# A change to a kernel

A Trainium2 kernel in raw Bass. Each change is traced through the code before it is run; then its result is given, and at the end why.

## The inputs

The reference program's inputs, by name, type and shape:

~~~text
x: float32 [8, 128, 256]
ctx_2048: float32 [8, 128, 256]
mask_SxS2_bc0: bool [128, 128]
mask_BxS2_bk0: bool [8, 128]
g_xattn: float32 [1]
g_ffn: float32 [1]
L0_xattn_Wq: float32 [256, 256]
L0_xattn_bq: float32 [256]
L0_xattn_Wk: float32 [64, 256]
L0_xattn_bk: float32 [64]
L0_xattn_Wv: float32 [64, 256]
L0_xattn_bv: float32 [64]
L0_xattn_Wo: float32 [256, 256]
L0_xattn_bo: float32 [256]
L0_ffn_router_w: float32 [256, 16]
L0_ffn_gate_w: float32 [16, 256, 96]
L0_ffn_up_w: float32 [16, 256, 96]
L0_ffn_down_w: float32 [16, 96, 256]
~~~

## The kernel

This version passes the check below. Parts that the changes do not touch are left out, as marked.

~~~python
import numpy as np
from contextlib import ExitStack
import concourse.bass as bass
from concourse import mybir
P = 128
NB = 8
L = 128
NT = NB * L
D = 256
DC = D // P
HD = 8
G = 8
R = 4
GH = G // 2
QR = GH * HD
NQ = 2
TH = NT // NQ
TPH = NB // NQ
E = 16
F = 96
EPS = 1e-5
BIG = float(2 ** 100)
SCALE = 1.0 / float(np.sqrt(np.float32(HD)))
VW = 32
KR = 3 * QR + 2 * G
SQ_BANK = (0, 1, 5)
KZ = 3
LEAD = 12
RAMP = (8, 9, 11, 13, 15, 16, 16, 18, 20)
CH = NB * G
FT = E * F // P
UL = 3
WR = 4
CR = 3
GUC = 2 * DC * P
C_ID, C_G, C_IOTA, C_EPS, C_MH, C_E, C_N = 0, 128, 144, 160, 168, 176, 180
# ... lines 37 to 41 left out
ALU = mybir.AluOpType
ACT = mybir.ActivationFunctionType
X = mybir.AxisListType.X
def group_of(i):
    return 2 * (i % 4) + i // 4
# ... lines 47 to 59 left out
def expert_rows():
    e = np.arange(2 * E)[:, None] % E
    return (np.arange(FT * P)[None, :] // F == e).astype(np.bool_)
def build(nc, x, ctx_in, m_qk, m_pad, g_x, g_f, Wq, bq, Wk, bk, Wv, bv, Wo, bo, Rw, Gw, Uw, Dw, consts, pick, out):
    es = ExitStack()
    with es:
        def sb(name, shape, dt=F32):
            return es.enter_context(nc.sbuf_tensor(name, shape, dt))
        def sem(name):
            return es.enter_context(nc.semaphore(name))
# ... lines 70 to 73 left out
        x_sb = sb("x_sb", [P, NB, D])
        xb_sb = sb("xb_sb", [P, NB, D])
        c_sb = sb("c_sb", [P, NB, D])
        xn = sb("xn", [P, NB, D])
# ... lines 78 to 80 left out
        NQW, NKW = DC * D, DC * P
        w_t = sb("w_t", [P, 2 * (NQW + NKW)], F32R)
        wq = [w_t[:, i * NQW:(i + 1) * NQW].rearrange("p (c n) -> p c n", c=DC) for i in range(2)]
        wkv = [w_t[:, 2 * NQW + i * NKW:2 * NQW + (i + 1) * NKW].rearrange("p (c n) -> p c n", c=DC) for i in range(2)]
# ... lines 85 to 89 left out
        NBC = 2 * R + 5
        bperm = sb("bperm", [NBC, P])
        bias = sb("bias", [P, 16])
# ... lines 93 to 107 left out
        gate = sb("gate", [P, 2])
        tg = sb("tg", [P, 2])
        stats = sb("stats", [P, NB, 6])
        mv = sb("mv", [P, NB, 2])
# ... lines 112 to 146 left out
        def gu_view(t, flat):
            return t[:].rearrange(flat)[:, 0:WR * GUC].rearrange("p (s m c f) -> p s m c f", s=WR, m=2, c=DC)
# ... lines 149 to 152 left out
        comb_d = nc.dram_tensor("comb_d", (E, NT), F32).ap()
        bank = [es.enter_context(nc.psum_tensor(f"bank{i}", [P, 512], F32)) for i in range(8)]
        d_cst, d_wkv, d_wq, d_wo, d_ctx, d_x, d_b, d_bo, d_mask, d_gate, d_rw = (
            sem(n) for n in ("d_cst", "d_wkv", "d_wq", "d_wo", "d_ctx", "d_x", "d_b", "d_bo", "d_mask", "d_gate",
                             "d_rw"))
# ... lines 158 to 169 left out
        var_ok = sem("var_ok")
        rstd_ok = sem("rstd_ok")
# ... lines 172 to 190 left out
        max_ok = sem("max_ok")
# ... lines 192 to 195 left out
        o_ok = sem("o_ok")
# ... lines 197 to 199 left out
        tg_ok = sem("tg_ok")
# ... lines 201 to 207 left out
        h_ok = sem("h_ok")
        y_done = sem("y_done")
        fin_ok = sem("fin_ok")
        PHASE_A = [("wkv",), ("cn",), ("xn",), ("wq",), ("bias",), ("kvn",), ("qn", 0), ("qn", 1),
                   ("cf",), ("xf",), ("kv", 0), ("q", 0, 0), ("q", 0, 1), ("MT", 0)]
        FAR_JOBS = [("cf",), ("xf",), ("kv", 0), ("q", 0, 0), ("q", 0, 1)]
        AT_SLOT = {("vn", 0): 0, ("c", 1, 0): 0, ("c", 1, 1): 1, ("kv", 1): 3, ("x", 1, 0): 7, ("x", 1, 1): 8,
                   ("q", 1, 0): 9, ("q", 1, 1): 10, ("wo",): 12, ("vn", 1): 16}
        NORM_SLOT = {}
        for b in range(NB):
# ... lines 218 to 225 left out
        ROUTE = {"SC": (48, 74), "SN": (49, 75), "best": (53, 76), "weights": (55, 77), "CT": (58, 79)}
# ... lines 227 to 229 left out
        ORDER = [(t, h) for h in range(NQ) for t in range(WR)] + [(t, h) for t in range(WR, FT) for h in range(NQ)]
        LASTN = {t: max(n for n, (u, _) in enumerate(ORDER) if u == t) for t in range(FT)}
        GATE_SLOT = {0: 57, 1: 64, 2: 70, 3: 73, 4: 77, 5: 80, 6: 81}
        UP_SLOT = {0: 64, 1: 66, 2: 70, 3: 74, 4: 77, 5: 80, 6: 81}
        SILU_SLOT = {0: 64, 1: 66, 2: 71, 3: 75, 4: 78, 5: 81, 6: 82}
        WEIGH_SLOT = {0: 66, 1: 70, 2: 74, 3: 77, 4: 83}
        DOWN_SLOT = {0: 68, 1: 72, 2: 76, 3: 78}
        SLOTS = 84
        LATER = sorted(AT_SLOT, key=lambda j: AT_SLOT[j])
        JOBS = PHASE_A + LATER
        NA = len(PHASE_A)
# ... lines 241 to 246 left out
        ln = {j: n for n, j in enumerate(j for j in JOBS if j[0] not in ("MT", "q", "kv", "kvn", "qn", "cf", "xf"))}
        def emptied(j):
            if j[0] == "MT":
                return mt_ok, j[1] + 1
            if j in FAR_JOBS:
                return far_lo, FAR_JOBS.index(j) + 1
            if j[0] == "kvn":
                return k_near, 2
            if j[0] == "qn":
                return q_near, 2 * (j[1] + 1)
            if j[0] == "q":
                return q_lo, j[2] + 1
            if j[0] == "kv":
                return k_ok, 2
            return job_lo, ln[j] + 1
        A_BANK = (2, 3, 4, 5, 6, 7, 2, 3, 4, 6, 4, 6, 7, 4)
        BANK = {j: A_BANK[n] if n < NA else 6 + n % 2 for n, j in enumerate(JOBS)}
        def jbank(j):
            return bank[BANK[j]]
        def before(j):
            same = [k for k in JOBS[:jn[j]] if BANK[k] == BANK[j]]
            return same[-1] if same else None
        def added_by_reduction(n):
            return bool(n % 2 and 2 * G <= n < CH - G)
        def issued(s):
            if s < 0:
                return G
            return RAMP[s] if s < len(RAMP) else min(CH, LEAD + s + 1)
        def ahead(s):
            return range(issued(s - 1), issued(s))
        def jobs_at(s):
            return [j for j in LATER if AT_SLOT.get(j) == s]
        def takes_at(s):
            return jobs_at(s - 1)
        def toks(t):
            return slice(t * L, (t + 1) * L)
        def half(h):
            return slice(h * TH, (h + 1) * TH)
        NEAR, FAR = slice(0, 2 * L), slice(2 * L, TH)
        def pieces(t):
            out_, at = [], P * t
            while at < P * (t + 1):
                e = at // F
                n = min((e + 1) * F, P * (t + 1)) - at
                out_.append((e, at - e * F, at - e * F + n, at - P * t))
                at += n
            return out_
        block = es.enter_context(nc.Block())
        @block.sync
        def _(sp):
            sp.dma_start(x_sb[:, 0:2, :], x[0:2].rearrange("b p d -> p b d")).then_inc(d_x0, 16)
            sp.dma_start(c_sb[:, 0:2, :], ctx_in[0:2].rearrange("b p d -> p b d")).then_inc(d_c0, 16)
            sp.dma_start(wq_n[:], Wq.rearrange("(o p) d -> p o d", p=P)).then_inc(d_wq, 16)
            sp.dma_start(mqk_u[:], m_qk).then_inc(d_mask, 16)
            sp.dma_start(x_sb[:, 2:TPH, :], x[2:TPH].rearrange("b p d -> p b d")).then_inc(d_x, 16)
            for hf in range(2):
                sp.dma_start(bperm[hf * R:(hf + 1) * R, 0:QR].rearrange("r (g d) -> r g d", g=GH),
                             bq.rearrange("(h g r d) -> h r g d", h=2, g=GH, r=R)[hf]).then_inc(d_b, 16)
            sp.dma_start(bperm[2 * R:2 * R + 2, 0:QR], bk.rearrange("(h n) -> h n", h=2)).then_inc(d_b, 16)
            for c in range(DC):
                for i in range(2):
                    sp.dma_start(bperm[2 * R + 3 + c:2 * R + 4 + c, 2 * i * QR:2 * (i + 1) * QR].rearrange("a (h g d) -> a h g d", h=2, g=GH),
                                 bq.rearrange("(a h g r d) -> a h g r d", a=1, h=2, g=GH, r=R)[:, :, :, 2 * c + i]).then_inc(d_b, 16)
            sp.dma_start(bperm[2 * R + 2:2 * R + 3, :].rearrange("a (u n) -> a u n", u=2),
                         bv.rearrange("(a n) -> a n", a=1).unsqueeze(1).to_broadcast([1, 2, 64])).then_inc(d_b, 16)
            sp.dma_start(pad_u[:], m_pad.rearrange("(a b) k -> a (b k)", a=1).to_broadcast([P, NB * L])).then_inc(d_mask, 16)
            sp.dma_start(c_sb[:, 2:TPH, :], ctx_in[2:TPH].rearrange("b p d -> p b d")).then_inc(d_ctx, 16)
            sp.dma_start(gate[:, 0:1], g_x.rearrange("(a n) -> a n", a=1).to_broadcast([P, 1])).then_inc(d_gate, 16)
            sp.dma_start(gate[:, 1:2], g_f.rearrange("(a n) -> a n", a=1).to_broadcast([P, 1])).then_inc(d_gate, 16)
            sp.dma_start(bo_b[:], bo.rearrange("(a n) -> a n", a=1).to_broadcast([P, D])).then_inc(d_bo, 16)
            def copy_near(r):
                sp.wait_ge(near_hi, 2 + 2 * (r + 1))
                sp.dma_start(q4[2 * QR:3 * QR, :, r, NEAR].bitcast(F32), q4[0:QR, :, r, NEAR].bitcast(F32)).then_inc(d_qn[r], 16)
            def spread_queries(h):
                at = FAR if h == 0 else slice(0, TH)
                to = slice(h * TH + at.start, h * TH + at.stop)
                sp.wait_ge(job_hi, hn["q", h, DC - 1] + 1)
                for k, qc in ((0, qc_hi[h]), (2, qc_hi[h]), (1, qc_lo[:])):
                    if k == 1:
                        sp.wait_ge(*emptied(("q", h, DC - 1)))
                    for i in range(4):
                        sp.dma_start(q4[k * QR:(k + 1) * QR, i % 2, i // 2::2, to].bitcast(F32),
                                     qc[i * QR:(i + 1) * QR, :, at if k == 1 or h else slice(0, 2 * L)].bitcast(F32)).then_inc(d_qc[h], 16)
            sp.wait_ge(d_x, 16)
            sp.dma_start(x_sb[:, TPH:NB, :], x[TPH:NB].rearrange("b p d -> p b d")).then_inc(d_x, 16)
            sp.wait_ge(d_ctx, 16)
            sp.dma_start(c_sb[:, TPH:NB, :], ctx_in[TPH:NB].rearrange("b p d -> p b d")).then_inc(d_ctx, 16)
            sp.dma_start(wo_n[:], Wo.rearrange("(o p) d -> p o d", p=P)).then_inc(d_wo, 16)
            sp.dma_start(rw_n[:], Rw.rearrange("(c p) e -> p c e", p=P)).then_inc(d_rw, 16)
            for r in range(R):
                copy_near(r)
            sp.wait_ge(job_hi, hn["kv", 0] + 2)
            sp.dma_start(k4[QR:2 * QR, :, FAR].bitcast(F32), k4[0:QR, :, FAR].bitcast(F32)).then_inc(d_kd[0], 16)
            spread_queries(0)
            sp.wait_ge(job_hi, hn["kv", 1] + 2)
            sp.dma_start(k4[QR:2 * QR, :, TH:NT].bitcast(F32), k4[0:QR, :, TH:NT].bitcast(F32)).then_inc(d_kd[1], 16)
            spread_queries(1)
            sp.wait_ge(job_done, jn["c", 1, 1] + 1)
            sp.wait_ge(mask_ok, 2)
            def load_tile(t):
                if t >= WR:
                    sp.wait_ge(wd_ok, t - WR + 1)
                s = t % WR
                for m, W in enumerate((Gw, Uw)):
                    for e, f0, f1, at in pieces(t):
                        sp.dma_start(raw_gu[:, s, m, :, at:at + f1 - f0],
                                     W[e, :, f0:f1].rearrange("(c p) f -> p c f", p=P)).then_inc(d_raw[s], 16)
                sp.dma_start(raw_d[:, s], Dw.rearrange("e f d -> (e f) d")[t * P:(t + 1) * P]).then_inc(d_raw[s], 16)
            def repeat_weights(n):
                t, h = ORDER[n]
                if t == 0:
                    sp.wait_ge(*emptied(("CT", h)))
                    sp.dma_start(comb_d[:, half(h)], comb_t[:, half(h)]).then_inc(d_comb[h], 16)
                    sp.wait_ge(d_comb[h], 16)
                if n >= CR:
                    sp.wait_ge(rep_used, n - CR + 1)
                for e, f0, f1, at in pieces(t):
                    sp.dma_start(c_rep[at:at + f1 - f0, n % CR],
                                 comb_d[e:e + 1, half(h)].to_broadcast([f1 - f0, TH])).then_inc(d_rep[n % CR], 16)
            for t in range(2 * WR):
                load_tile(t)
# ... lines 368 to 371 left out
            for y in range(NB // 2):
                sp.wait_ge(fin_ok, y + 1)
                sp.dma_start(out[2 * y:2 * y + 2].rearrange("b p d -> p b d"), x_sb[:, 2 * y:2 * y + 2]).then_inc(d_out, 16)
            sp.wait_ge(d_out, 16 * (NB // 2))
        rep_count = []
# ... lines 377 to 382 left out
        def _(pool):
            n_own = [0]
            def step(ins):
                n_own[0] += 1
                ins.then_inc(pool_step, 1)
                pool.wait_ge(pool_step, n_own[0])
            def inverse_deviation(k, t0, n):
                pool.wait_ge(var_ok, k + 1)
                step(pool.tensor_tensor(vare[:, t0:t0 + n], mv[:, t0:t0 + n, 1], cst[:, C_EPS:C_EPS + n], ALU.add))
                power = pool.tensor_tensor(rstd[:, t0:t0 + n], vare[:, t0:t0 + n], cst[:, C_MH:C_MH + n], ALU.pow)
                if 1 < k < 3 + NB - 1:
                    step(power)
                    step(pool.tensor_tensor(nmr[:, t0:t0 + n], mv[:, t0:t0 + n, 0], rstd[:, t0:t0 + n], ALU.mult))
                    pool.tensor_scalar(nmr[:, t0:t0 + n], nmr[:, t0:t0 + n], -1.0, None, ALU.mult).then_inc(rstd_ok, 1)
                else:
                    power.then_inc(rstd_ok, 1)
            pool.memset(k4[:].bitcast(F32), 1.0)
            pool.memset(zero[:], 0.0).then_inc(pool_init, 1)
            pool.memset(vz[:], 0.0).then_inc(pool_init, 1)
            pool.wait_ge(d_cst, 16)
            inverse_deviation(0, 0, 2)
            pool.wait_ge(pool_init, 2)
            for sub in range(2):
                pool.memset(vz[:, :, sub::2, 16 * sub + HD:16 * sub + HD + 1], 1.0)
            pool.memset(mt[:].bitcast(F32), 0.0)
            pool.tensor_scalar(ident_w[:, 0:QR], ident[:, 0:QR], 0.0, None, ALU.mult).then_inc(pool_init, 1)
            pool.tensor_scalar(ident_w[:, QR:QR + P], ident, -1.0, None, ALU.mult).then_inc(pool_init, 1)
            pool.tensor_copy(ident_b[:], ident).then_inc(pool_init, 1)
            inverse_deviation(1, 2, 2)
            def separate_keys(b):
                if b >= KZ:
                    pool.wait_ge(st_done, G * (b - KZ + 1))
                s = b % KZ
                for hf in range(2):
                    if b == 0:
                        pool.wait_ge(k_near, hf + 1)
                    if b == 2:
                        pool.wait_ge(*emptied(("kv", 0)))
                    if b in (2, TPH):
                        pool.wait_ge(d_kd[b // TPH], 16)
                    g = slice(GH * hf, GH * (hf + 1))
                    ins = pool.tensor_tensor(
                        kz[0:KR, s, g],
                        k4[0:KR, hf, toks(b)].bitcast(F32).unsqueeze(1).to_broadcast([KR, GH, L]),
                        cst[0:KR, C_G + GH * hf:C_G + GH * (hf + 1)].unsqueeze(2).to_broadcast([KR, GH, L]), ALU.mult)
                    ins.then_inc(kz_ok, 1)
# ... lines 429 to 432 left out
            pool.tensor_tensor(cmask[:, 1:NB], padf[:, L:NB * L].rearrange("p (b k) -> p b k", b=NB - 1),
                               mqk[:].unsqueeze(1).to_broadcast([P, NB - 1, L]), ALU.add).then_inc(mask_ok, 1)
            separate_keys(1)
            separate_keys(2)
            pool.wait_ge(tg_ok, 1)
            pool.wait_ge(d_bo, 16)
            step(pool.tensor_tensor(bo_b[:], bo_b[:], tg[:, 0:1].to_broadcast([P, D]), ALU.mult))
            inverse_deviation(2, TPH, TPH)
            def add_bias(b):
                pool.tensor_tensor(xb_sb[:, b], x_sb[:, b], bo_b[:], ALU.add).then_inc(xb_ok, 1)
            add_bias(0)
            add_bias(1)
            def split_weights(t):
                s = t % WR
                pool.wait_ge(d_raw[s], raw_count[t])
                if t == 0:
                    pool.wait_ge(job_done, jn["kv", 1] + 1)
                    pool.wait_ge(d_qc[1], 16 * 3 * 4)
                gu = raw_gu[:, s]
                if t >= WR:
                    pool.wait_ge(u_done, LASTN[t - WR] + 1)
                step(pool.tensor_tensor(w_gu[0][:, s], gu, zero[:].unsqueeze(2).unsqueeze(3).to_broadcast([P, 2, DC, P]), ALU.add))
                pool.tensor_tensor(w_gu[1][:, s], gu, w_gu[0][:, s].bitcast(F32), ALU.subtract).then_inc(w_ok, 1)
                if t >= WR:
                    pool.wait_ge(y_done, 2 * (LASTN[t - WR] + 1))
                step(pool.tensor_tensor(w_d[0][:, s], raw_d[:, s], zero[:].to_broadcast([P, D]), ALU.add))
                pool.tensor_tensor(w_d[1][:, s], raw_d[:, s], w_d[0][:, s].bitcast(F32), ALU.subtract).then_inc(wd_ok, 1)
            def second_over_first(h):
                t4 = slice(h * TPH, (h + 1) * TPH)
                pool.wait_ge(dif_ok, h + 1)
                pool.tensor_tensor(e2[:, t4], cst[:, C_E:C_E + TPH], dif[:, t4], ALU.pow).then_inc(e2_ok, 1)
            for b in range(NB):
                if b + KZ < NB:
                    if b + KZ == TPH:
                        pool.wait_ge(*emptied(("kv", 1)))
                    separate_keys(b + KZ)
                if b == 1:
# ... lines 470 to 474 left out
                    split_weights(b - 2)
                if b == TPH + 1:
                    second_over_first(0)
                inverse_deviation(3 + b, b, 1)
            second_over_first(1)
            pool.wait_ge(comb_ok, NQ)
            for t in range(WR, FT):
                split_weights(t)
        @block.scalar
        def _(sc):
            sc.dma_start(cst[:], consts).then_inc(d_cst, 16)
            sc.dma_start(wkv_n[0:64, :], Wk).then_inc(d_wkv, 16)
            sc.dma_start(wkv_n[64:128, :], Wv).then_inc(d_wkv, 16)
            def high(j):
                sc.wait_ge(job_done, jn[j] + 1)
                ps, k = jbank(j), j[0]
                if k == "wkv":
                    ins = nc.scalar.copy(wkv[0], ps[:, 0:NKW].rearrange("p (c n) -> p c n", c=DC))
                elif k == "wq":
                    for c in range(DC):
                        ins = nc.scalar.copy(wq[0][:, c].rearrange("p (r g d) -> p r g d", r=R, g=G),
                                             ps[:, c * D:(c + 1) * D].rearrange("p (g r d) -> p r g d", g=G, r=R))
                elif k == "wo":
                    ins = nc.scalar.copy(wo[0][:], ps[:].rearrange("p (c n) -> p c n", c=DC))
                elif k in ("cn", "xn", "cf", "xf"):
                    ins = nc.scalar.copy((cT if k[0] == "c" else xT)[0][:, :, NEAR if k[1] == "n" else FAR],
                                         ps[:].rearrange("p (c n) -> p c n", c=DC))
                elif k in ("c", "x"):
                    ins = nc.scalar.copy((cT if k == "c" else xT)[0][:, j[2], half(j[1])], ps[:])
                elif k == "kv":
                    to, at = (FAR, FAR) if j[1] == 0 else (half(1), slice(0, TH))
                    for hf in range(2):
                        ins = nc.scalar.activation(k4[0:QR, hf, to], ps[QR * hf:QR * (hf + 1), at],
                                                   ACT.Identity, bias=bias[QR * hf:QR * (hf + 1), 2 * R + hf:2 * R + hf + 1])
                        if hf == 0:
                            ins.then_inc(job_hi, 1)
                elif k == "q":
                    at = FAR if j[1] == 0 else slice(0, TH)
                    ins = nc.scalar.activation(qc_hi[j[1]][:, j[2]], ps[:, at], ACT.Identity,
                                               bias=bias[:, 2 * R + 3 + j[2]:2 * R + 4 + j[2]])
                elif k == "MT":
                    for r in range(R):
                        src = ps[r * P // R:r * P // R + 2 * G, 0:L].unsqueeze(1).to_broadcast([2 * G, 2, L])
                        ins = nc.scalar.copy(q4[3 * QR:KR, :, r, toks(j[1])], src)
                    ins.then_inc(mt_ok, 1)
                    return
                elif k == "AT":
                    if j[1]:
                        sc.wait_ge(job_done, jn["WO", j[1] - 1] + 1)
                    ins = nc.scalar.copy(aT[0][:], ps[:, 0:D].rearrange("p (c q) -> p c q", c=DC))
                elif k == "YT":
                    ins = nc.scalar.copy(xT[0][:, :, toks(j[1])], ps[:, 0:D].rearrange("p (c q) -> p c q", c=DC))
                ins.then_inc(job_hi, 1)
            def far_low(j):
                sc.wait_ge(far_sub, FAR_JOBS.index(j) + 1)
                ps, k = jbank(j), j[0]
                if k in ("cf", "xf"):
                    ins = nc.scalar.copy((cT if k == "cf" else xT)[1][:, :, FAR], ps[:].rearrange("p (c n) -> p c n", c=DC))
                elif k == "kv":
                    nc.scalar.activation(k4[2 * QR:3 * QR, 0, FAR], ps[0:QR, FAR], ACT.Identity, bias=bias[0:QR, 2 * R:2 * R + 1])
                    ins = nc.scalar.activation(k4[2 * QR:3 * QR, 1, FAR], ps[QR:2 * QR, FAR], ACT.Identity,
                                               bias=bias[QR:2 * QR, 2 * R + 1:2 * R + 2])
                else:
                    ins = nc.scalar.activation(qc_lo[:, j[2], FAR], ps[:, FAR], ACT.Identity,
                                               bias=bias[:, 2 * R + 3 + j[2]:2 * R + 4 + j[2]])
                ins.then_inc(far_lo, 1)
            def keys_near_high():
                for hf in range(2):
                    nc.scalar.activation(k4[0:QR, hf, NEAR], jbank(("kvn",))[QR * hf:QR * (hf + 1), NEAR],
                                         ACT.Identity, bias=bias[QR * hf:QR * (hf + 1), 2 * R + hf:2 * R + hf + 1]).then_inc(near_hi, 1)
            def queries_near_high(c):
                sc.wait_ge(job_done, jn["qn", c] + 1)
                for i in range(4):
                    hf, r, src = i % 2, 2 * c + i // 2, QR * i
                    nc.scalar.activation(q4[0:QR, hf, r, NEAR], jbank(("qn", c))[src:src + QR, NEAR], ACT.Identity,
                                         bias=bias[src:src + QR, hf * R + r:hf * R + r + 1]).then_inc(near_hi, 1)
            def take_values(j, to, at):
                nc.scalar.activation(vT[64:128, to], jbank(j)[64:128, at], ACT.Identity,
                                     bias=bias[64:128, 2 * R + 2:2 * R + 3]).then_inc(v_ok, 1)
            for j in PHASE_A[0:4]:
                high(j)
            sc.wait_ge(d_gate, 32)
            nc.scalar.activation(tg[:], gate[:], ACT.Tanh).then_inc(tg_ok, 1)
            sc.wait_ge(*emptied(("bias",)))
            sc.wait_ge(pool_init, 1)
            sc.wait_ge(job_done, jn["kvn",] + 1)
            keys_near_high()
            queries_near_high(0)
            take_values(("kvn",), NEAR, NEAR)
            queries_near_high(1)
            high(("cf",))
            high(("xf",))
            far_low(("cf",))
            far_low(("xf",))
            high(("kv", 0))
            take_values(("kv", 0), FAR, FAR)
            high(("q", 0, 0))
            far_low(("kv", 0))
            high(("q", 0, 1))
            far_low(("q", 0, 0))
            high(("MT", 0))
            far_low(("q", 0, 1))
            def copy_o(b):
                sc.wait_ge(pv_done, 2 * b + 2)
                if b:
                    sc.wait_ge(job_done, jn["TO", b - 1] + 1)
                nc.scalar.copy(o_sb[:], bank[4][:]).then_inc(o_ok, 1)
            def normalise(k, t):
                sc.wait_ge(rstd_ok, k + 1)
                nc.scalar.activation(xn[:, t], x_sb[:, t], ACT.Identity, bias=nmr[:, t:t + 1], scale=rstd[:, t:t + 1]).then_inc(xn_ok, 1)
            def silu(n):
                sc.wait_ge(g_done, n + 1)
                if n >= 2:
                    sc.wait_ge(u_free, n - 1)
                nc.scalar.activation(act_g[:, n % 2], bank[0][:], ACT.Silu).then_inc(a_ok, 1)
            for s in range(SLOTS):
# ... lines 591 to 595 left out
                if s < CH:
                    b, i = s // G, s % G
                    sc.wait_ge(st_done, s + 1)
                    if b and i % 4 == 0:
                        sc.wait_ge(pv_done, 2 * (b - 1) + i // 4 + 1)
                    nc.scalar.activation(pT[:, i // 4, i % 4, :], bank[2 + s % 2][:], ACT.Exp,
                                         scale=SCALE).then_inc(p_done, 1)
                if s == SILU_SLOT[0]:
                    silu(0)
                if s % G == 1 and G < s < CH + G:
                    copy_o(s // G - 1)
                if s in (4, 5):
                    for t in (2 * s - 4, 2 * s - 3):
                        normalise(2, t)
                for b in range(NB - 1):
                    if s == NORM_SLOT[b]:
                        if b == 0:
                            sc.wait_ge(d_qc[0], 16 * 3 * 4)
                        normalise(3 + b, b)
                for n, at in SILU_SLOT.items():
                    if n and s == at:
                        silu(n)
# ... lines 618 to 620 left out
        def _(ve):
            n_own = [0]
            def own(ins):
                n_own[0] += 1
                return ins.then_inc(vec, 1)
            def settle():
                ve.wait_ge(vec, n_own[0])
            def statistics(t0, n):
                for t in range(t0, t0 + n):
                    own(nc.vector.bn_stats(stats[:, t], x_sb[:, t]))
                settle()
                for t in range(t0, t0 + n):
                    ins = nc.vector.bn_aggr(mv[:, t], stats[:, t])
                ins.then_inc(var_ok, 1)
            def normalise(k, t0, n):
                ve.wait_ge(rstd_ok, k + 1)
                for t in range(t0, t0 + n):
                    ins = nc.vector.tensor_scalar(xn[:, t], x_sb[:, t], mv[:, t, 0:1], rstd[:, t:t + 1],
                                                  ALU.subtract, ALU.mult)
                ins.then_inc(xn_ok, 1)
            def minus(dst, ps, hi):
                return nc.vector.tensor_tensor(dst, ps, hi.bitcast(F32), ALU.subtract)
            def minus_biased(dst, ps, col, hi):
                return nc.vector.scalar_tensor_tensor(dst, ps, col, hi.bitcast(F32), ALU.add, ALU.subtract)
            def keys_near_low():
                for hf in range(2):
                    ve.wait_ge(near_hi, hf + 1)
                    nc.vector.tensor_copy(k4[QR:2 * QR, hf, NEAR], k4[0:QR, hf, NEAR].bitcast(F32))
                    minus_biased(k4[2 * QR:3 * QR, hf, NEAR], jbank(("kvn",))[QR * hf:QR * (hf + 1), NEAR],
                                 bias[0:QR, 2 * R + hf:2 * R + hf + 1], k4[0:QR, hf, NEAR]).then_inc(k_near, 1)
            def queries_near_low(c, parts):
                for i in parts:
                    ve.wait_ge(near_hi, 2 + 4 * c + i + 1)
                    hf, r, src = i % 2, 2 * c + i // 2, QR * i
                    ins = minus_biased(q4[QR:2 * QR, hf, r, NEAR], jbank(("qn", c))[src:src + QR, NEAR],
                                       bias[0:QR, hf * R + r:hf * R + r + 1], q4[0:QR, hf, r, NEAR])
                    if hf:
                        ins.then_inc(q_near, 1)
            def queries_low(h, c, at):
                minus_biased(qc_lo[:, c, at], jbank(("q", h, c))[:, at], bias[:, 2 * R + 3 + c:2 * R + 4 + c],
                             qc_hi[h][:, c, at]).then_inc(q_lo, 1)
            def take(j):
# ... lines 663 to 701 left out
                elif k == "TO":
                    b = j[1]
                    v = ps[:].rearrange("p (r g c) -> p r g c", r=R, c=VW // 2)
                    if b:
                        ve.wait_ge(*emptied(("TO", b - 1)))
                        ve.wait_ge(job_done, jn["AT", b - 1] + 1)
                    own(nc.vector.reciprocal(rden[:], v[:, :, :, HD]))
# ... lines 709 to 728 left out
                if k == "WO":
                    ve.wait_ge(*emptied(j))
                    statistics(j[1], 1)
            ve.wait_ge(d_x0, 16)
            statistics(0, 2)
            take(("wkv",))
            normalise(0, 0, 2)
            take(("cn",))
            take(("xn",))
            ve.wait_ge(d_x, 16)
            statistics(2, 2)
            take(("wq",))
            ve.wait_ge(d_b, 128)
            nc.vector.tensor_copy(bperm[0:2 * R + 2, QR:P].rearrange("p (u n) -> p u n", n=QR),
                                  bperm[0:2 * R + 2, 0:QR].unsqueeze(1).to_broadcast([2 * R + 2, P // QR - 1, QR])).then_inc(brow_ok, 1)
            ve.wait_ge(d_mask, 32)
            nc.vector.tensor_scalar(mqk[:], mqk_u[:], -BIG, None, ALU.mult).then_inc(masks_f, 1)
            nc.vector.tensor_scalar(padf[:, 0:L], pad_u[:, 0:L], -BIG, None, ALU.mult).then_inc(masks_f, 1)
            take(("bias",))
            ve.wait_ge(pool_init, 1)
            keys_near_low()
            normalise(1, 2, 2)
            queries_near_low(0, (0, 1, 2, 3))
            def row_max(n):
                r, hf = n % G // 2, n % 2
                ve.wait_ge(s_done, n + 1)
                if n >= G:
                    ve.wait_ge(m_parts, n // G)
                if added_by_reduction(n):
                    ve.wait_ge(max_ok, n - 1)
                    for g in range(4):
                        ins = nc.vector.tensor_tensor_reduce(masked[:, g], bank[SQ_BANK[n % 3]][:, g * L:(g + 1) * L], cmask[:, n // G],
                                                             -1.0, 4.0 * BIG, ALU.add, ALU.min, mneg[:, r, 4 * hf + g:4 * hf + g + 1])
                    ins.then_inc(max_ok, 1)
                    return
                nc.vector.tensor_reduce(mneg[:, r, 4 * hf:4 * hf + 4], bank[SQ_BANK[n % 3]][:].rearrange("p (g k) -> p g k", g=4),
                                        X, ALU.max, negate=True).then_inc(max_ok, 1)
            def max_parts(b):
                ve.wait_ge(max_ok, G * (b + 1))
                if b:
                    ve.wait_ge(job_done, jn["MT", b - 1] + 1)
                else:
                    ve.wait_ge(pool_init, 5)
                own(nc.vector.tensor_copy(mt[:, :, 0:G], mneg[:]))
                settle()
                nc.vector.tensor_tensor(mt[:, :, G:2 * G], mneg[:], mt[:, :, 0:G].bitcast(F32), ALU.subtract).then_inc(m_parts, 1)
            def best_two(h):
                ve.wait_ge(*emptied(("SN", h)))
                tiles = range(h * TPH, (h + 1) * TPH)
                t4 = slice(h * TPH, (h + 1) * TPH)
# ... lines 779 to 806 left out
            def gated(n):
                ve.wait_ge(a_ok, n + 1)
                ve.wait_ge(u_done, n + 1)
                if n == 0:
                    ve.wait_ge(pv_done, 2 * NB)
                if n >= UL:
                    ve.wait_ge(rep_used, n - UL + 1)
                nc.vector.tensor_tensor(h_su[:, n % UL], act_g[:, n % 2], bank[1][:], ALU.mult).then_inc(u_free, 1)
            def weigh(n):
                ve.wait_ge(u_free, n + 1)
                ve.wait_ge(d_rep[n % CR], rep_count[n])
                if n:
                    ve.wait_ge(h_ok, n)
                nc.vector.tensor_tensor(h_all, h_su[:, n % UL], c_rep[:, n % CR], ALU.mult).then_inc(rep_used, 1)
                ve.wait_ge(rep_used, n + 1)
                if n >= 2:
                    ve.wait_ge(y_done, 2 * (n - 1))
                own(nc.vector.tensor_copy(hh[:, n % 2], h_all))
                settle()
                nc.vector.tensor_tensor(hl[:, n % 2], h_all, hh[:, n % 2].bitcast(F32), ALU.subtract).then_inc(h_ok, 1)
# ... lines 827 to 832 left out
            max_parts(0)
            ve.wait_ge(d_x, 32)
            for s in range(SLOTS):
                if s < TPH:
                    own(nc.vector.bn_stats(stats[:, TPH + s], x_sb[:, TPH + s]))
                if s == TPH - 1:
                    settle()
                    for t in range(TPH, NB):
                        ins = nc.vector.bn_aggr(mv[:, t], stats[:, t])
                    ins.then_inc(var_ok, 1)
                if s == NORM_SLOT[NB - 1]:
                    ve.wait_ge(rstd_ok, 3 + NB)
                    nc.vector.tensor_scalar(xn[:, NB - 1], x_sb[:, NB - 1], mv[:, NB - 1, 0:1], rstd[:, NB - 1:NB],
                                            ALU.subtract, ALU.mult).then_inc(xn_last, 1)
                if s == 20:
# ... lines 848 to 881 left out
        def _(pe):
            def mm(dst, a, b, start, stop):
                return nc.tensor.matmul(dst, a, b, start=start, stop=stop, skip_group_check=True)
            def three(dst, st, mv_, chunks, first=True):
                terms = [(st[0], mv_[0]), (st[0], mv_[1]), (st[1], mv_[0])]
                last = None
                for c in range(chunks):
                    for k, (a, b) in enumerate(terms):
                        last = mm(dst, a(c), b(c), first and c == 0 and k == 0, c == chunks - 1 and k == 2)
                return last
            def part_of(j):
                if j[0] in ("kvn", "qn"):
                    return NEAR, NEAR, "n"
                return (FAR, FAR, "f") if j[1] == 0 else (half(1), slice(0, TH), "")
            def subtract_high(j):
                ps, k = jbank(j), j[0]
                pe.wait_ge(job_hi, hn[j] + (2 if k == "kv" else 1))
                if k in ("cf", "xf"):
                    for c in range(DC):
                        ins = mm(ps[:, c * 2 * L:(c + 1) * 2 * L], ident_w[:, QR:QR + P], (cT if k == "cf" else xT)[0][:, c, FAR], False, True)
                elif k == "kv":
                    for hf in range(2):
                        ins = mm(ps[0:2 * QR, FAR], ident_w[0:QR, QR * (1 - hf):QR * (3 - hf)], k4[0:QR, hf, FAR], False, True)
                else:
                    ins = mm(ps[:, FAR], ident_w[:, QR:QR + P], qf_hi[:, j[2]], False, True)
                ins.then_inc(far_sub, 1)
# ... lines 908 to 1006 left out
            def scores_q(n):
                b, r, hf = n // G, n % G // 2, n % 2
                if n >= 3:
                    pe.wait_ge(max_ok, n - 2)
                if n % G < 2:
                    pe.wait_ge(kz_ok, 2 * b + hf + 1)
                if b == 0 and hf == 0:
                    pe.wait_ge(q_near, r + 1)
                    pe.wait_ge(d_qn[r], 16)
                if n == G:
                    pe.wait_ge(mask_ok, 2)
                if n in (2 * G, TPH * G):
                    pe.wait_ge(d_qc[b // TPH], 16 * 3 * 4)
                s, g4, ps = b % KZ, slice(4 * hf, 4 * hf + 4), bank[SQ_BANK[n % 3]]
                bare = added_by_reduction(n)
                ins = mm(ps[:], q4[0:3 * QR, hf, r, toks(b)], kz[0:3 * QR, s, g4].rearrange("p g k -> p (g k)"), True, bare)
                if bare:
                    ins.then_inc(s_done, 1)
                    return
                mm(ps[:], ident_b[:], cmask[:, b].unsqueeze(1).to_broadcast([P, 4, L]), False, True).then_inc(s_done, 1)
            def scores_k(n):
                b, g = n // G, group_of(n % G)
                if n >= 2:
                    pe.wait_ge(p_done, n - 1)
                if n < 2:
                    pe.wait_ge(*emptied(("qn", n)))
                if g == 0:
                    pe.wait_ge(*emptied(("MT", b)))
                s, ps = b % KZ, bank[2 + n % 2][:].rearrange("p (r q) -> p r q", r=R)
                mm(ps, cmask[:, b], ident_b[:].unsqueeze(1).to_broadcast([P, R, L]), True, False)
                mm(ps, kz[0:KR, s, g], q4[0:KR, g // GH, :, toks(b)], False, True).then_inc(st_done, 1)
            def weigh_values(b, sub):
                pe.wait_ge(p_done, G * b + 4 * sub + 4)
                if sub == 0:
                    pe.wait_ge(*((o_ok, b) if b else emptied(("MT", 0))))
                for j in range(4):
                    ins = mm(bank[4][VW * j:VW * (j + 1), :], vz[:, b, 2 * j + sub], pT[:, sub, j], sub == 0, sub == 1)
                ins.then_inc(pv_done, 1)
            def up(n, parts=(0, 1)):
                t, h = ORDER[n]
                s = t % WR
                pe.wait_ge(w_ok, t + 1)
                pe.wait_ge(*emptied(("YT", (h + 1) * TPH - 1)))
                if n == 0:
                    pe.wait_ge(max_ok, CH)
                for m in parts:
                    done, free = ((g_done, a_ok), (u_done, u_free))[m]
# ... lines 1054 to 1057 left out
            def down(n):
# ... lines 1059 to 1064 left out
                if h and ORDER[n - 1][1] == 0 and t == 0:
                    pe.wait_ge(o_ok, NB)
                for u in range(TPH):
                    ins = three(bank[2 + (h * TPH + u) // 2][:, u % 2 * D:(u % 2 + 1) * D],
                                [lambda c, i=i: (hh, hl)[i][:, n % 2, toks(u)] for i in range(2)],
                                [lambda c, i=i: w_d[i][:, s] for i in range(2)], 1, first=(t == 0 and u % 2 == 0))
                    if u % 2:
                        ins.then_inc(y_done, 1)
            def keep_busy(count):
                for _ in range(count):
                    mm(bank[5][:, 0:P], ident_b[:], ident_b[:], True, True)
            pe.wait_ge(pool_init, 5)
            pe.wait_ge(*emptied(("wq",)))
            keep_busy(20)
            pe.wait_ge(mask_ok, 1)
# ... lines 1080 to 1088 left out
            subtract_high(("xf",))
            job(("kv", 0))
            scores_q(5)
            job(("q", 0, 0))
            scores_q(6)
            subtract_high(("kv", 0))
            job(("q", 0, 1))
            scores_q(7)
            subtract_high(("q", 0, 0))
            pe.wait_ge(max_ok, 6)
            keep_busy(12)
            job(("MT", 0))
            subtract_high(("q", 0, 1))
            keep_busy(18)
            for s in range(SLOTS):
                if s < CH:
                    scores_k(s)
                for n in ahead(s):
                    scores_q(n)
                if s % G == 5 and s < CH:
                    weigh_values(s // G, 0)
# ... lines 1110 to 1125 left out
_INS = ['x', 'ctx_2048', 'mask_SxS2_bc0', 'mask_BxS2_bk0', 'g_xattn', 'g_ffn', 'L0_xattn_Wq', 'L0_xattn_bq',
        'L0_xattn_Wk', 'L0_xattn_bk', 'L0_xattn_Wv', 'L0_xattn_bv', 'L0_xattn_Wo', 'L0_xattn_bo',
        'L0_ffn_router_w', 'L0_ffn_gate_w', 'L0_ffn_up_w', 'L0_ffn_down_w']
def kernel(**inputs):
# ... lines 1130 to 1133 left out
    for name in _INS:
        a = np.ascontiguousarray(inputs[name])
        arrays[f"in_{name}"] = a
        args.append(nc.dram_tensor(f"in_{name}", a.shape, mybir.dt.from_np(a.dtype), kind="ExternalInput").ap())
    c = shape_constants()
    arrays["shape_constants"] = c
    args.append(nc.dram_tensor("shape_constants", c.shape, F32, kind="ExternalInput").ap())
    c = expert_rows()
    arrays["expert_rows"] = c
    args.append(nc.dram_tensor("expert_rows", c.shape, U8, kind="ExternalInput").ap())
    args.append(nc.dram_tensor("out_0", (NB, L, D), F32, kind="ExternalOutput").ap())
# ... lines 1145 to 1148 left out
~~~

## The check

Each version is built for the chip and then run in the instruction-level simulator with its race detector on. The run must end, and the outputs must be finite and agree with the reference within bounds. A version can fail by a data race, a semaphore race, a deadlock, NaN or inf, wrong values, a read of memory that it has not written, or a refusal by the build. The simulator fills memory that was never written with NaN and refuses most reads of bytes that still belong to an earlier tile.

## Change 1, to the kernel above

~~~diff
--- before.py
+++ after.py
@@ -208,10 +208,10 @@
         h_ok = sem("h_ok")
         y_done = sem("y_done")
         fin_ok = sem("fin_ok")
-        PHASE_A = [("wkv",), ("cn",), ("xn",), ("wq",), ("bias",), ("kvn",), ("qn", 0), ("qn", 1),
-                   ("cf",), ("xf",), ("kv", 0), ("q", 0, 0), ("q", 0, 1), ("MT", 0)]
+        PHASE_A = [("wkv",), ("cn",), ("xn",), ("wq",), ("kvn",), ("bias",), ("qn", 0), ("qn", 1),
+                   ("cf",), ("xf",), ("kv", 0), ("MT", 0), ("q", 0, 0), ("q", 0, 1)]
         FAR_JOBS = [("cf",), ("xf",), ("kv", 0), ("q", 0, 0), ("q", 0, 1)]
-        AT_SLOT = {("vn", 0): 0, ("c", 1, 0): 0, ("c", 1, 1): 1, ("kv", 1): 3, ("x", 1, 0): 7, ("x", 1, 1): 8,
+        AT_SLOT = {("vn", 0): 1, ("c", 1, 0): 2, ("c", 1, 1): 3, ("kv", 1): 4, ("x", 1, 0): 7, ("x", 1, 1): 8,
                    ("q", 1, 0): 9, ("q", 1, 1): 10, ("wo",): 12, ("vn", 1): 16}
         NORM_SLOT = {}
         for b in range(NB):
@@ -259,7 +259,7 @@
             if j[0] == "kv":
                 return k_ok, 2
             return job_lo, ln[j] + 1
-        A_BANK = (2, 3, 4, 5, 6, 7, 2, 3, 4, 6, 4, 6, 7, 4)
+        A_BANK = (2, 3, 4, 5, 7, 6, 2, 3, 4, 6, 4, 7, 6, 7)
         BANK = {j: A_BANK[n] if n < NA else 6 + n % 2 for n, j in enumerate(JOBS)}
         def jbank(j):
             return bank[BANK[j]]
@@ -295,20 +295,10 @@
         @block.sync
         def _(sp):
             sp.dma_start(x_sb[:, 0:2, :], x[0:2].rearrange("b p d -> p b d")).then_inc(d_x0, 16)
+            sp.dma_start(x_sb[:, 2:TPH, :], x[2:TPH].rearrange("b p d -> p b d")).then_inc(d_x, 16)
             sp.dma_start(c_sb[:, 0:2, :], ctx_in[0:2].rearrange("b p d -> p b d")).then_inc(d_c0, 16)
             sp.dma_start(wq_n[:], Wq.rearrange("(o p) d -> p o d", p=P)).then_inc(d_wq, 16)
             sp.dma_start(mqk_u[:], m_qk).then_inc(d_mask, 16)
-            sp.dma_start(x_sb[:, 2:TPH, :], x[2:TPH].rearrange("b p d -> p b d")).then_inc(d_x, 16)
-            for hf in range(2):
-                sp.dma_start(bperm[hf * R:(hf + 1) * R, 0:QR].rearrange("r (g d) -> r g d", g=GH),
-                             bq.rearrange("(h g r d) -> h r g d", h=2, g=GH, r=R)[hf]).then_inc(d_b, 16)
-            sp.dma_start(bperm[2 * R:2 * R + 2, 0:QR], bk.rearrange("(h n) -> h n", h=2)).then_inc(d_b, 16)
-            for c in range(DC):
-                for i in range(2):
-                    sp.dma_start(bperm[2 * R + 3 + c:2 * R + 4 + c, 2 * i * QR:2 * (i + 1) * QR].rearrange("a (h g d) -> a h g d", h=2, g=GH),
-                                 bq.rearrange("(a h g r d) -> a h g r d", a=1, h=2, g=GH, r=R)[:, :, :, 2 * c + i]).then_inc(d_b, 16)
-            sp.dma_start(bperm[2 * R + 2:2 * R + 3, :].rearrange("a (u n) -> a u n", u=2),
-                         bv.rearrange("(a n) -> a n", a=1).unsqueeze(1).to_broadcast([1, 2, 64])).then_inc(d_b, 16)
             sp.dma_start(pad_u[:], m_pad.rearrange("(a b) k -> a (b k)", a=1).to_broadcast([P, NB * L])).then_inc(d_mask, 16)
             sp.dma_start(c_sb[:, 2:TPH, :], ctx_in[2:TPH].rearrange("b p d -> p b d")).then_inc(d_ctx, 16)
             sp.dma_start(gate[:, 0:1], g_x.rearrange("(a n) -> a n", a=1).to_broadcast([P, 1])).then_inc(d_gate, 16)
@@ -390,7 +380,7 @@
                 pool.wait_ge(var_ok, k + 1)
                 step(pool.tensor_tensor(vare[:, t0:t0 + n], mv[:, t0:t0 + n, 1], cst[:, C_EPS:C_EPS + n], ALU.add))
                 power = pool.tensor_tensor(rstd[:, t0:t0 + n], vare[:, t0:t0 + n], cst[:, C_MH:C_MH + n], ALU.pow)
-                if 1 < k < 3 + NB - 1:
+                if 0 < k < NQ + NB - 1:
                     step(power)
                     step(pool.tensor_tensor(nmr[:, t0:t0 + n], mv[:, t0:t0 + n, 0], rstd[:, t0:t0 + n], ALU.mult))
                     pool.tensor_scalar(nmr[:, t0:t0 + n], nmr[:, t0:t0 + n], -1.0, None, ALU.mult).then_inc(rstd_ok, 1)
@@ -400,7 +390,7 @@
             pool.memset(zero[:], 0.0).then_inc(pool_init, 1)
             pool.memset(vz[:], 0.0).then_inc(pool_init, 1)
             pool.wait_ge(d_cst, 16)
-            inverse_deviation(0, 0, 2)
+            inverse_deviation(0, 0, TPH)
             pool.wait_ge(pool_init, 2)
             for sub in range(2):
                 pool.memset(vz[:, :, sub::2, 16 * sub + HD:16 * sub + HD + 1], 1.0)
@@ -408,7 +398,6 @@
             pool.tensor_scalar(ident_w[:, 0:QR], ident[:, 0:QR], 0.0, None, ALU.mult).then_inc(pool_init, 1)
             pool.tensor_scalar(ident_w[:, QR:QR + P], ident, -1.0, None, ALU.mult).then_inc(pool_init, 1)
             pool.tensor_copy(ident_b[:], ident).then_inc(pool_init, 1)
-            inverse_deviation(1, 2, 2)
             def separate_keys(b):
                 if b >= KZ:
                     pool.wait_ge(st_done, G * (b - KZ + 1))
@@ -437,7 +426,7 @@
             pool.wait_ge(tg_ok, 1)
             pool.wait_ge(d_bo, 16)
             step(pool.tensor_tensor(bo_b[:], bo_b[:], tg[:, 0:1].to_broadcast([P, D]), ALU.mult))
-            inverse_deviation(2, TPH, TPH)
+            inverse_deviation(1, TPH, TPH)
             def add_bias(b):
                 pool.tensor_tensor(xb_sb[:, b], x_sb[:, b], bo_b[:], ALU.add).then_inc(xb_ok, 1)
             add_bias(0)
@@ -475,7 +464,7 @@
                     split_weights(b - 2)
                 if b == TPH + 1:
                     second_over_first(0)
-                inverse_deviation(3 + b, b, 1)
+                inverse_deviation(NQ + b, b, 1)
             second_over_first(1)
             pool.wait_ge(comb_ok, NQ)
             for t in range(WR, FT):
@@ -485,6 +474,16 @@
             sc.dma_start(cst[:], consts).then_inc(d_cst, 16)
             sc.dma_start(wkv_n[0:64, :], Wk).then_inc(d_wkv, 16)
             sc.dma_start(wkv_n[64:128, :], Wv).then_inc(d_wkv, 16)
+            for hf in range(2):
+                sc.dma_start(bperm[hf * R:(hf + 1) * R, 0:QR].rearrange("r (g d) -> r g d", g=GH),
+                             bq.rearrange("(h g r d) -> h r g d", h=2, g=GH, r=R)[hf]).then_inc(d_b, 16)
+            sc.dma_start(bperm[2 * R:2 * R + 2, 0:QR], bk.rearrange("(h n) -> h n", h=2)).then_inc(d_b, 16)
+            for c in range(DC):
+                for i in range(2):
+                    sc.dma_start(bperm[2 * R + 3 + c:2 * R + 4 + c, 2 * i * QR:2 * (i + 1) * QR].rearrange("a (h g d) -> a h g d", h=2, g=GH),
+                                 bq.rearrange("(a h g r d) -> a h g r d", a=1, h=2, g=GH, r=R)[:, :, :, 2 * c + i]).then_inc(d_b, 16)
+            sc.dma_start(bperm[2 * R + 2:2 * R + 3, :].rearrange("a (u n) -> a u n", u=2),
+                         bv.rearrange("(a n) -> a n", a=1).unsqueeze(1).to_broadcast([1, 2, 64])).then_inc(d_b, 16)
             def high(j):
                 sc.wait_ge(job_done, jn[j] + 1)
                 ps, k = jbank(j), j[0]
@@ -553,8 +552,6 @@
                                      bias=bias[64:128, 2 * R + 2:2 * R + 3]).then_inc(v_ok, 1)
             for j in PHASE_A[0:4]:
                 high(j)
-            sc.wait_ge(d_gate, 32)
-            nc.scalar.activation(tg[:], gate[:], ACT.Tanh).then_inc(tg_ok, 1)
             sc.wait_ge(*emptied(("bias",)))
             sc.wait_ge(pool_init, 1)
             sc.wait_ge(job_done, jn["kvn",] + 1)
@@ -564,16 +561,16 @@
             queries_near_high(1)
             high(("cf",))
             high(("xf",))
+            sc.wait_ge(d_gate, 32)
+            nc.scalar.activation(tg[:], gate[:], ACT.Tanh).then_inc(tg_ok, 1)
             far_low(("cf",))
             far_low(("xf",))
             high(("kv", 0))
             take_values(("kv", 0), FAR, FAR)
+            far_low(("kv", 0))
+            high(("MT", 0))
             high(("q", 0, 0))
-            far_low(("kv", 0))
             high(("q", 0, 1))
-            far_low(("q", 0, 0))
-            high(("MT", 0))
-            far_low(("q", 0, 1))
             def copy_o(b):
                 sc.wait_ge(pv_done, 2 * b + 2)
                 if b:
@@ -600,18 +597,20 @@
                         sc.wait_ge(pv_done, 2 * (b - 1) + i // 4 + 1)
                     nc.scalar.activation(pT[:, i // 4, i % 4, :], bank[2 + s % 2][:], ACT.Exp,
                                          scale=SCALE).then_inc(p_done, 1)
+                if s < DC:
+                    far_low(("q", 0, s))
                 if s == SILU_SLOT[0]:
                     silu(0)
                 if s % G == 1 and G < s < CH + G:
                     copy_o(s // G - 1)
                 if s in (4, 5):
                     for t in (2 * s - 4, 2 * s - 3):
-                        normalise(2, t)
+                        normalise(1, t)
                 for b in range(NB - 1):
                     if s == NORM_SLOT[b]:
                         if b == 0:
                             sc.wait_ge(d_qc[0], 16 * 3 * 4)
-                        normalise(3 + b, b)
+                        normalise(NQ + b, b)
                 for n, at in SILU_SLOT.items():
                     if n and s == at:
                         silu(n)
@@ -730,24 +729,29 @@
                     ve.wait_ge(*emptied(j))
                     statistics(j[1], 1)
             ve.wait_ge(d_x0, 16)
-            statistics(0, 2)
+            for t in range(TPH):
+                if t == 2:
+                    ve.wait_ge(d_x, 16)
+                own(nc.vector.bn_stats(stats[:, t], x_sb[:, t]))
+            settle()
+            for t in range(TPH):
+                ins = nc.vector.bn_aggr(mv[:, t], stats[:, t])
+            ins.then_inc(var_ok, 1)
+            normalise(0, 0, 2)
             take(("wkv",))
-            normalise(0, 0, 2)
             take(("cn",))
             take(("xn",))
-            ve.wait_ge(d_x, 16)
-            statistics(2, 2)
-            take(("wq",))
             ve.wait_ge(d_b, 128)
             nc.vector.tensor_copy(bperm[0:2 * R + 2, QR:P].rearrange("p (u n) -> p u n", n=QR),
                                   bperm[0:2 * R + 2, 0:QR].unsqueeze(1).to_broadcast([2 * R + 2, P // QR - 1, QR])).then_inc(brow_ok, 1)
+            take(("wq",))
+            take(("bias",))
             ve.wait_ge(d_mask, 32)
             nc.vector.tensor_scalar(mqk[:], mqk_u[:], -BIG, None, ALU.mult).then_inc(masks_f, 1)
             nc.vector.tensor_scalar(padf[:, 0:L], pad_u[:, 0:L], -BIG, None, ALU.mult).then_inc(masks_f, 1)
-            take(("bias",))
+            normalise(0, 2, 2)
             ve.wait_ge(pool_init, 1)
             keys_near_low()
-            normalise(1, 2, 2)
             queries_near_low(0, (0, 1, 2, 3))
             def row_max(n):
                 r, hf = n % G // 2, n % 2
@@ -841,7 +845,7 @@
                         ins = nc.vector.bn_aggr(mv[:, t], stats[:, t])
                     ins.then_inc(var_ok, 1)
                 if s == NORM_SLOT[NB - 1]:
-                    ve.wait_ge(rstd_ok, 3 + NB)
+                    ve.wait_ge(rstd_ok, NQ + NB)
                     nc.vector.tensor_scalar(xn[:, NB - 1], x_sb[:, NB - 1], mv[:, NB - 1, 0:1], rstd[:, NB - 1:NB],
                                             ALU.subtract, ALU.mult).then_inc(xn_last, 1)
                 if s == 20:
@@ -1038,7 +1042,7 @@
             def weigh_values(b, sub):
                 pe.wait_ge(p_done, G * b + 4 * sub + 4)
                 if sub == 0:
-                    pe.wait_ge(*((o_ok, b) if b else emptied(("MT", 0))))
+                    pe.wait_ge(*((o_ok, b) if b else emptied(("kv", 0))))
                 for j in range(4):
                     ins = mm(bank[4][VW * j:VW * (j + 1), :], vz[:, b, 2 * j + sub], pT[:, sub, j], sub == 0, sub == 1)
                 ins.then_inc(pv_done, 1)
@@ -1089,20 +1093,19 @@
             subtract_high(("xf",))
             job(("kv", 0))
             scores_q(5)
-            job(("q", 0, 0))
             scores_q(6)
             subtract_high(("kv", 0))
+            scores_q(7)
+            pe.wait_ge(max_ok, 6)
+            keep_busy(18)
+            job(("MT", 0))
+            job(("q", 0, 0))
             job(("q", 0, 1))
-            scores_q(7)
-            subtract_high(("q", 0, 0))
-            pe.wait_ge(max_ok, 6)
-            keep_busy(12)
-            job(("MT", 0))
-            subtract_high(("q", 0, 1))
-            keep_busy(18)
             for s in range(SLOTS):
                 if s < CH:
                     scores_k(s)
+                if s < DC:
+                    subtract_high(("q", 0, s))
                 for n in ahead(s):
                     scores_q(n)
                 if s % G == 5 and s < CH:
~~~

### Trace

1. Hunks in order.
- PHASE_A: `bias`/`kvn` swapped, `MT 0` moved before `q 0 0`. AT_SLOT: vn0 0→1, c10 0→2, c11 1→3, kv1 3→4.
- A_BANK: permuted with the reordered jobs; only `MT 0` gets a new bank, 7 instead of 4.
- SP: x tiles 2:4 load earlier; the eight `bperm` DMAs (`d_b`) leave this queue.
- Pool: one `inverse_deviation(0, 0, TPH)`; indices 1, NQ+b; condition `0 < k < NQ + NB - 1`.
- Scalar: `bperm` DMAs arrive; Tanh moves after `high(("xf",))`; far_low of q0 moves into slots 0 and 1; MT before q; normalise indices.
- Vector: four-tile statistics, `normalise(0, 0, 2)` and `(0, 2, 2)`, reordered takes; wait `NQ + NB`.
- PE: `weigh_values` waits for kv0; MT before q jobs; subtract_high of q0 in slots 0 and 1.

2. Banks. New pairing: wkv 2, cn 3, xn 4, wq 5, kvn 7, bias 6, qn0 2, qn1 3, cf 4, xf 6, kv0 4, MT0 7, q00 6, q01 7. `before` gives qn0→wkv, qn1→cn, cf→xn, xf→bias, kv0→cf, MT0→kvn, q00→xf, q01→MT0. LATER keeps its order (vn0, c10, c11, kv1, ...), so from n=14: vn0 6, c10 7, c11 6, kv1 7, as before. kvn and bias keep banks 7 and 6. NA stays 14.

3. Does MT0 overwrite bank 7 while kvn is still being read? `emptied(("kvn",))` is `k_near` 2, which covers Vector but not `take_values(("kvn",), NEAR, NEAR)` on Scalar. PE earlier executes `subtract_high(("kv", 0))`, waiting `job_hi` to hn+2. Those increments come from `high(("kv", 0))`, which follows take_values on Scalar's strict FIFO. Bank 7 is free by then.

4. Does q01 overwrite MT0? `emptied(MT0)` is `mt_ok` 1, put on the last of the four copies of the job, all in Scalar order. q00 on bank 6 follows xf: `far_lo` 2. vn0 on bank 6 follows q00: `far_lo` 4, given by `far_low(("q", 0, 0))` at Scalar slot 0. c10 on bank 7 follows q01: `far_lo` 5, Scalar slot 1. The PE jobs stand at slots 1 and 2, so each producer is earlier.

5. Accumulation: subtract_high(q00) adds to bank 6 with start False. Between `job(("q", 0, 0))` and it come q01 (bank 7) and scores_k(0) (bank 2). For q01: scores_k(0), the bank 6 subtraction, no scores_q at slot 0 (issued(-1)=8, issued(0)=8), scores_k(1) on bank 3. No job sits at slot 0, so no clear of the bits intervenes.

6. Bank 4: could weigh_values(0,0) clobber kv0? It now waits `emptied(("kv", 0))`, i.e. `far_lo` 3. Scalar order is high(kv0), take_values(kv0), far_low(kv0), so the wait also covers the value read; MT no longer uses bank 4. It closes.

7. Possible cycle around MT0. PE: subtract_high(kv0) needs high(kv0), which needs only job kv0. scores_q(7) needs `max_ok` 5, then wait 6 before keep_busy on bank 5 (last used by scores_q(5), read by row_max(5)). MT0 depends on max_parts(0), which needs eight maxima and pool_init 5; scores_q(7) is already issued. Scalar waits far_sub 3 in far_low(kv0), issued before scores_q(7), then MT0's job_done 12. PE's q01 waits mt_ok, which Scalar supplies before asking for q00's job_done 13. PE slot 0 runs scores_k(0) (mt_ok 1 is in), then subtract_high(q00) after high(q00). Scalar slot 0 takes exp(0), then far_low with far_sub 4. Slot 1 repeats with 5. No circle.

8. far_sub and far_lo order: cf, xf, kv0, q00, q01 on both engines, agreeing with FAR_JOBS. job_hi order wkv, cn, xn, wq, cf, xf, kv0 twice, q00, q01 is unchanged because MT returns before that increment. The lines forming `hn` are left out; swapping non-incrementing jobs leaves the printed order intact.

9. job_done with the kvn/bias swap: Vector take(bias) needs 6, Scalar needs job_lo 5 and kvn's 5. The PE statements that issue the first eight jobs are left out; if they walk PHASE_A the counts match, and nothing printed shows otherwise. `ln` gives wkv 0, cn 1, xn 2, wq 3, bias 4 and Vector takes in that order. kvn needs wkv and cn split, both before `d_b` on Vector; bias needs the brow_ok copy, which comes before take(wq). No circle is visible.

10. Statistics. bn_stats of tiles 0,1 after d_x0, tiles 2,3 after d_x 16; settle; four bn_aggr, last increments var_ok to 1. SP issues the second d_x DMA only after its own wait for 16, so the value 16 has one meaning. Pool reads four columns of C_EPS 160..163 and C_MH 168..171, within eight-wide tables. rstd_ok 1 serves both normalise(0,...) calls. Slot 3 brings var_ok 2, k=1; WO tiles bring 3..10 for k=2..9.

11. nmr: written for k 1..8, read by Scalar for normalise(1, 4..7) and normalise(2..8, tiles 0..6). k=9 (tile 7) takes the power branch and Vector reads mv and rstd with rstd_ok 10. The increments total 1+1+8=10. xn_ok still gets two from Vector, then Scalar's; Scalar's slot-4 normalise needs rstd_ok 2, which follows Vector's slot-3 var_ok, after both Vector increments. Counts and order hold.

12. Is a `bperm` read early? DMAs: 2+1+4+1=8, so 128, and Vector waits exactly that. Rows 0–9 and 10 are disjoint per DMA; rows 11–12 take two DMAs each, disjoint by columns. Scalar issues HWDGE copies as SP did, with the same access patterns, and no cast or accumulate. The Trainium skill says the full count means all data landed.

13. Tanh: `d_gate` 32, then tg_ok. Pool waits tg_ok after separate_keys(2), which needs far_lo 3; Tanh precedes the far_low calls on Scalar, needing nothing from that Pool step. Pool's masks do not depend on it.

14. weigh_values(0,0) at slot 5 reads vz with no direct wait for vn0. Formerly c11 at slot 1 on bank 6 forced PE to wait for vn0's job_lo. Now c11 is at slot 3, bank 6, `before` = vn0, hence the same wait, still ahead of slot 5. vn0's input vT needs v_ok 2, issued by Scalar before far_low(kv0).

15. kv1 at slot 4 consumes c11 from slot 3; its takes fall at slot 4 (takes_at). x11 at 8 and q10 at 9 have the same one-slot distance. Vector slot 4 needs scores_q up to n=12, issued by PE at slot 4; the job calls in the loop are left out, but the ahead loop is printed ahead of weigh_values and that stretch. separate_keys(4) comes far later. SP's spread_queries(0) gets far_lo 5 at slot 1, and scores_q(16) appears at slot 7, so d_qc[0] arrives without a circle. `max_parts(1)` waits MT0's job_done before rewriting mt.

16. Weighing: riskiest is MT0 on bank 7 over kvn's value half; `pe.wait_ge(job_hi, hn[j] + (2 if k == "kv" else 1))` closes it through Scalar order. Residual doubt is the unseen job issue order and the hidden `job` waits. No printed fault remains, so a pass is forecast.

Verdict before the run: it passes the check (chance of passing: 80 in 100).

### Result

The version passed the check. It also gave the right result on a Trainium2 chip.

## Why change 1 passed

A near version deadlocked:

~~~text
DeadlockException: Deadlock detected!
simulate(): machine quiescent with 29 timeline(s) still parked — deadlock:
  core 0 I-1012: parked on SemWait { wait: SyncWait { sync_type: semaphore, id: 147, ant_name: Some("job_done"), wait_mode: sem_ge_imm, wait_value: Some(16), wait_reg: None }, receive_overhead_ns: 11 }
  core 0 I-2067: parked on SemWait { wait: SyncWait { sync_type: semaphore, id: 144, ant_name: Some("far_lo"), wait_mode: sem_ge_imm, wait_value: Some(5), wait_reg: None }, receive_overhead_ns: 12 }
[cut]
~~~

From that version to this one:

~~~diff
--- before.py
+++ after.py
@@ -212,5 +212,5 @@
                    ("cf",), ("xf",), ("kv", 0), ("MT", 0), ("q", 0, 0), ("q", 0, 1)]
         FAR_JOBS = [("cf",), ("xf",), ("kv", 0), ("q", 0, 0), ("q", 0, 1)]
-        AT_SLOT = {("vn", 0): 0, ("c", 1, 0): 0, ("c", 1, 1): 1, ("kv", 1): 3, ("x", 1, 0): 7, ("x", 1, 1): 8,
+        AT_SLOT = {("vn", 0): 1, ("c", 1, 0): 2, ("c", 1, 1): 3, ("kv", 1): 4, ("x", 1, 0): 7, ("x", 1, 1): 8,
                    ("q", 1, 0): 9, ("q", 1, 1): 10, ("wo",): 12, ("vn", 1): 16}
         NORM_SLOT = {}
@@ -1043,5 +1043,5 @@
                 pe.wait_ge(p_done, G * b + 4 * sub + 4)
                 if sub == 0:
-                    pe.wait_ge(*((o_ok, b) if b else emptied(("MT", 0))))
+                    pe.wait_ge(*((o_ok, b) if b else emptied(("kv", 0))))
                 for j in range(4):
                     ins = mm(bank[4][VW * j:VW * (j + 1), :], vz[:, b, 2 * j + sub], pT[:, sub, j], sub == 0, sub == 1)
~~~

The easiest place to break is bank 7 at the start of the slot loop. `("c", 1, 0)` is job 15, so it takes bank 6 + 15 % 2 = 7, whose previous owner is `("q", 0, 1)`. That job is in `FAR_JOBS`, so its bank is free at `far_lo` 5. Scalar gives this in slot 1 with `far_low(("q", 0, 1))`, which first waits for `far_sub` 5. PE gives that in slot 1 with `subtract_high(("q", 0, s))`.

The passing table puts `("c", 1, 0)` at slot 2, after both, and `("vn", 0)` at slot 1, after `far_lo` 4 from slot 0.

The near version kept `("c", 1, 0): 0`. PE, likely I-2067, then waits in slot 0 for `far_lo` 5, whose chain begins with its own slot-1 matmul. The other printed wait, `job_done` 16, is the completion of job 15, the same `("c", 1, 0)`; its waiter is likely a consumer of that job. The message names no engines and is cut, so this pairing is an inference from the values.

In the kernel before the change, `subtract_high(("q", 0, 1))` on PE and `far_low(("q", 0, 1))` on Scalar both stood ahead of the slot loops, so slot 0 was safe there. The deciding rule comes from the code: a bank's next job must follow, in PE order, the matmul that leads to its release.

The trace in hindsight. The forecast was right. Step 4 decided it: `far_lo` 4 for bank 6 and 5 for bank 7, with "The PE jobs stand at slots 1 and 2, so each producer is earlier". The near run shows the deadlock when those jobs stand at slot 0.

Step 15 is false in "scores_q up to n=12, issued by PE at slot 4": `RAMP[3]` is 13 and `RAMP[4]` is 15, so slot 4 issues 13 and 14, while n=12 is issued in slot 3. The verdict does not depend on it.

Step 9 rested on left-out lines for the first eight jobs, and step 15 for where the loop calls `job`. The pass settles those doubts about a deadlock for this version.

To carry over. When a matmul that a bank's release depends on moves into a loop slot, check that the next job on that bank is issued after that matmul in the same in-order PE stream, and follow the release semaphore back to its first producer.
